# A change to a kernel

A Trainium2 kernel in raw Bass. Each change is traced through the code before it is run; then its result is given, and at the end why.

## The inputs

The reference program's inputs, by name, type and shape:

~~~text
x: float32 [6250, 128]
src: int32 [100000]
dst: int32 [100000]
edge_attr_16: float32 [100000, 16]
L0_gnn_Wq: float32 [128, 128]
L0_gnn_Wk: float32 [128, 128]
L0_gnn_Wv: float32 [128, 128]
L0_gnn_W0: float32 [128, 128]
L0_gnn_ln1_g: float32 [128]
L0_gnn_ln1_b: float32 [128]
L0_gnn_fc1_w: float32 [128, 512]
L0_gnn_fc1_b: float32 [512]
L0_gnn_fc2_w: float32 [512, 128]
L0_gnn_fc2_b: float32 [128]
L0_gnn_ln2_g: float32 [128]
L0_gnn_ln2_b: float32 [128]
L1_gnn_req_emb: float32 [1, 16]
L1_gnn_W1f: float32 [160, 128]
L1_gnn_b1f: float32 [128]
L1_gnn_W2f: float32 [128, 128]
L1_gnn_b2f: float32 [128]
L1_gnn_W1b: float32 [160, 128]
L1_gnn_b1b: float32 [128]
L1_gnn_W2b: float32 [128, 128]
L1_gnn_b2b: float32 [128]
L1_gnn_Wu: float32 [128, 128]
L1_gnn_bu: float32 [128]
L1_gnn_eps: float32 [1]
~~~

## The kernel

This version passes the check below. Parts that the changes do not touch are left out, as marked.

~~~python
from contextlib import ExitStack
import concourse.bass as bass
from concourse import mybir
F32 = mybir.dt.float32
BF16 = mybir.dt.bfloat16
I32 = mybir.dt.int32
ALU = mybir.AluOpType
ACT = mybir.ActivationFunctionType
AX_X = mybir.AxisListType.X
ds = bass.ds
P = 128
N = 6250
D = 128
E = 100000
H = 8
DH = D // H
FF = 512
FC = FF // P
EA = 16
HALF = E // 2
EPS = 1e-5
BIG = 1e30
AW = DH + 1
RW = H * AW
QKV = 3 * D
W = P
G = 14
CH = G * P
NW = N + W
PIECES = ((0, 4), (4, 3), (7, 4), (11, 3))
NP_ = len(PIECES)
PVA = 7
HW = H * G
RING = 4
TE = 112
NB0 = -(-E // CH)
ALL0 = (NB0 + 1) * CH
DB = CH + 2
DC = G + 2
LEAD = 2 * RING
ITERS0 = -(-(NB0 + N // W - LEAD) // RING)
assert RING * ITERS0 + LEAD + 4 <= TE <= P
BLK = -(-HALF // CH)
NB = 2 * BLK
# ... lines 45 to 47 left out
SKIP = NB * CH - (BASE1 + HALF)
HEAD1 = HALF - (CH - SKIP)
END1 = NB * CH
TF = 6
# ... lines 52 to 54 left out
EG = 7
KE = EG * EA
KR = KE - EA
EN = EG * D
NE = G // EG
MAGIC = 1.5 * 2 ** 23
FAR = 1e5
BASE = 8
LATE = 3 + 2 * (EG - 1)
EP, EQ = 80, 625
PT, PG = 49, 7
PGROUPS = PT // PG
PN = P * PT
FULL = N // PT
LAST = N - FULL * PT
assert PT == PG * PGROUPS and FULL == P - 1
WHOLE = 112
TAB = PN + W
def gnn_kernel(nc, x, src, dst, ea, wq, wk, wv, w0, ln1g, ln1b, fc1w, fc1b, fc2w, fc2b, ln2g, ln2b,
               req, w1f, b1f, w2f, b2f, w1b, b1b, w2b, b2b, wu, bu, eps, out):
    with ExitStack() as ctx:
        def dram(name, shape, dt):
            return nc.dram_tensor(name, shape, dt, kind="Internal").ap()
        def sb(name, shape, dt=F32):
            return ctx.enter_context(nc.sbuf_tensor(name, shape, dt))
        def sem(name):
            return ctx.enter_context(nc.semaphore(name))
# ... lines 82 to 94 left out
        ident = identw[:, 0:P]
        iota_row = sb("iota_row", [P, P])
        iota_col = sb("iota_col", [P, 1])
        ones = sb("ones", [P, P])
        w0_sb = sb("w0_sb", [P, D])
        fc1_sb = sb("fc1_sb", [P, FF])
        fc2_sb = sb("fc2_sb", [P, FC, D])
# ... lines 102 to 105 left out
        b2_row = sb("b2_row", [1, D])
# ... lines 107 to 122 left out
        ARENA = 32864
        arena = sb("arena", [P, ARENA])
        top = [0]
        def carve(n, start=None):
            if start is not None:
                top[0] = start
            a = arena[:, top[0]:top[0] + n]
            top[0] += n
            assert top[0] <= ARENA, top[0]
            return a
# ... lines 133 to 152 left out
        yb = carve(P + 1)
# ... lines 154 to 156 left out
        av = carve(D)
        uc = carve(2)
# ... lines 159 to 168 left out
        KVR = 3
# ... lines 170 to 176 left out
        FW = 2304
# ... lines 178 to 204 left out
        def node_buf(n):
            a = xs[:, used[0]:used[0] + n]
            used[0] += n
            assert used[0] <= PT * D
            return a
        xw = node_buf(RING * D)
# ... lines 211 to 214 left out
        h1Tr = node_buf(W)
        ffT = node_buf(FC * W)
# ... lines 217 to 220 left out
        sh = node_buf(RING * W)
# ... lines 222 to 232 left out
        ps = ctx.enter_context(nc.psum_tensor("ps", [P, 8 * 512], F32))
        def bank(b, n=1):
            return ps[:, b * 512:(b + n) * 512]
# ... lines 236 to 246 left out
        s_dv = sem("s_dv"); s_wq = sem("s_wq"); s_init = sem("s_init")
# ... lines 248 to 256 left out
        l_ra = sem("l_ra"); l_avT = sem("l_avT"); l_over = sem("l_over")
# ... lines 258 to 276 left out
        v3 = lambda a, b: a.rearrange("p (b c) -> p b c", b=b)
# ... lines 278 to 281 left out
        def bases(eng, *pairs):
            for s_, lag in pairs:
                eng.sem_inc(s_, BASE - lag)
        def counter(eng, name, start):
            c = eng.alloc_register(name)
            eng.reg_mov(c, start)
            return c
        def passes4(eng, one_pass, n, depth=3):
            for c in range(RING):
                one_pass(c, *(c - k if c >= k else None for k in range(depth + 1)))
            with eng.Fori(0, n) as i:
                for c in range(RING):
                    one_pass(c, *(i * RING + (c + RING - k) for k in range(depth + 1)))
            for c in range(depth):
                one_pass(c, *(n * RING + (c + RING - k) if k > c else None for k in range(depth + 1)))
        def passes8(eng, one_pass, n):
            for c in range(LEAD):
                one_pass(c % RING, *(c - k if c >= k else None for k in range(9)))
            with eng.Fori(0, n) as i:
                for c in range(RING):
                    one_pass(c, *(i * RING + (c + LEAD - k) for k in range(9)))
            for c in range(8):
                one_pass(c % RING, *(n * RING + (c + LEAD - k) if k > c else None for k in range(9)))
        def linker(eng, s_):
            made = eng.alloc_register("made")
            eng.reg_mov(made, 0)
            def link(ins, apart=False):
                ins.then_inc(s_, 1)
                eng.reg_add(made, made, 1)
                if apart:
                    eng.wait_ge(s_, 1)
                eng.wait_ge(s_, made)
            return link
        @block.sync
        def _(sp):
# ... lines 317 to 330 left out
            def store_rows(i):
                u = slots[i][0]
                sp.wait_ge(s_ca, acts(i * PG + PG - 1))
                sp.wait_ge(s_cv, vecs(i * PG + PG - 1))
                sp.dma_start(by_row(kvq_tab, i * PG, PG), kvst_s[:, u, :, :]).then_inc(s_kvo[u], 16)
            entry0 = lambda chunk, f, top_: sp.value_load(tab_sb[0][0:1, ds(chunk + f * TE, 1)], min_val=0, max_val=top_)
            by_lane = lambda a: a.rearrange("(p g) -> p g", g=G)
            def load_index(chunk, r):
                off = entry0(chunk, 0, NB * CH)
                sp.dma_start(v3(idx, RING)[:, r, :], by_lane(i0[ds(off, CH)])).then_inc(l_ix[r], 16)
            def load_heads(chunk, r):
                off = entry0(chunk, 0, NB * CH)
                sp.dma_start(v3(dcol, RING)[:, r, 0:G], by_lane(d0[ds(off, CH)])).then_inc(l_ld[r], 16)
                sp.dma_start(v3(dcol, RING)[:, r, G:DC], by_lane(d0[ds(off + G, CH)])[:, 0:2]).then_inc(l_ld[r], 16)
            def load_line(chunk):
                off = entry0(chunk, 0, NB * CH)
                sp.dma_start(dstb, d0[ds(off, DB)].rearrange("(a n) -> a n", a=1).to_broadcast([P, DB])).then_inc(l_db, 16)
            def load_queries(chunk, u):
                base = entry0(chunk, 1, N)
                sp.dma_start(v3(qwin, 2)[:, u, :], kvq_tab[ds(base, W), 2 * D:QKV]).then_inc(l_qw[u], 16)
            def first_loads():
                sp.wait_ge(s_tab0, 2)
                sp.wait_ge(s_arr, 16 * 3)
                sp.wait_ge(s_d0, 48)
                for c in range(RING):
                    off = sp.value_load(tab_sb[0][0:1, ds(c, 1)], min_val=0, max_val=NB * CH)
                    sp.dma_start(v3(idx, RING)[:, c, :], by_lane(i0[ds(off, CH)])).then_inc(l_ix[c], 16)
                    if c == 0:
                        sp.dma_start(dstb, d0[ds(off, DB)].rearrange("(a n) -> a n", a=1).to_broadcast([P, DB])).then_inc(l_db, 16)
                    if c < 2:
                        sp.dma_start(v3(dcol, RING)[:, c, 0:G], by_lane(d0[ds(off, CH)])).then_inc(l_ld[c], 16)
                        sp.dma_start(v3(dcol, RING)[:, c, G:DC], by_lane(d0[ds(off + G, CH)])[:, 0:2]).then_inc(l_ld[c], 16)
# ... lines 363 to 385 left out
            def load_features(chunk, r):
                base = entry0(chunk, 2, N - W)
                sp.dma_start(v3(xw, RING)[:, r, :], x[ds(base, W), :]).then_inc(l_xw[r], 16)
                lower = entry0(chunk, 3, W)
                sp.dma_start(v3(sh, RING)[:, r, :], moves[ds(lower, P), :]).then_inc(l_xw[r], 16)
            def store_y(chunk, u):
                base = entry0(chunk, 1, N)
                sp.wait_ge(s_init, 3)
                sp.wait_ge(n_ys, turned8)
                sp.wait_ge(s_init, 3)
                sp.wait_ge(n_yo, written)
                sp.sem_inc(n_yfree, 1)
                sp.dma_start(y_tab.rearrange("(n w) d -> n (w d)", w=2)[ds(base, W), :], v3(yst, 2)[:, u, :]).then_inc(n_yo, 16)
                sp.reg_add(written, written, 16)
            def load_chunk(chunk, r):
                off = sp.value_load(tab_sb[1][0:1, ds(TF * chunk, 1)], min_val=0, max_val=NB * CH)
                rows_at = sp.value_load(tab_sb[1][0:1, ds(TF * chunk + 5, 1)], min_val=0, max_val=E - CH)
                sp.dma_start(v3(eat, RING)[:, r, :], ea[ds(rows_at, CH), :].rearrange("(p g) f -> p (g f)", g=G)).then_inc(m_at[r], 16)
                sp.dma_start(v3(idx1, RING)[:, r, :], i1[ds(off, CH)].rearrange("(p g) -> p g", g=G)).then_inc(m_ix[r], 16)
                sp.dma_start(v3(dcol1, RING)[:, r, :], d1[ds(off, CH)].rearrange("(p g) -> p g", g=G)).then_inc(m_ld[r], 16)
            def sp_edges(r, new, a_, b_, c_, e_, f_, g_, h_, k_):
                u = r % 2
                if new is not None:
# ... lines 409 to 425 left out
                if b_ is not None:
                    sp.wait_ge(s_tab0, 3)
                    sp.wait_ge(s_move, 32)
                    if new is None:
                        sp.wait_ge(n_fc2, 1 if a_ is not None else 2)
                    elif g_ is not None:
                        sp.wait_ge(l_cd, seen)
                    load_features(b_, (r + 2) % RING)
                if k_ is not None:
# ... lines 435 to 446 left out
            def late_loads(c):
                if c == 0:
# ... lines 449 to 453 left out
                    sp.dma_start(fc1_sb[:, :], fc1w).then_inc(s_wn, 16)
                    sp.dma_start(fc2_sb[:, :, :], fc2w.rearrange("(c p) d -> p c d", p=P)).then_inc(s_wn, 16)
                if c == 1:
                    sp.wait_ge(s_tabo, 48)
# ... lines 458 to 460 left out
                    sp.dma_start(g2_rows[:, :], row(ln2g).to_broadcast([P, D])).then_inc(s_wn, 16)
                    sp.dma_start(b2_row[:, :], row(ln2b)).then_inc(s_wn, 16)
                    sp.dma_start(fc1b_sb[:, :], fc1b.rearrange("(c p) -> p c", p=P), allow_slow_non_contiguous=True).then_inc(s_wn, 16)
                    for k, t in enumerate((ln1g, ln1b, fc2b)):
                        sp.dma_start(ln1_cols[:, k:k + 1], t.rearrange("(p a) -> p a", a=1)).then_inc(s_wn, 16)
# ... lines 466 to 484 left out
            for r in range(RING):
                sp.wait_ge(s_init, 3)
                sp.wait_ge(l_ix[r], all_i)
                sp.wait_ge(l_ld[r], all_d if r < 2 else all_f)
            sp.wait_ge(s_init, 3)
            sp.wait_ge(l_db, all_l)
            sp.wait_ge(l_qw[0], all_e)
            sp.wait_ge(l_qw[1], all_e)
            sp.sem_inc(l_over, 1)
            sp.wait_ge(s_init, 3)
            sp.wait_ge(n_yo, written)
            sp.sem_inc(m_y, 1)
# ... lines 497 to 502 left out
            sp.sem_inc(f_dma, 32)
            def sp_msgs(r, new, a_, b_, c_):
                u = r % 2
                if new is not None:
# ... lines 507 to 528 left out
        def _(pool):
            g = nc.gpsimd
            g.memset(identw[:, :], 0.0).then_inc(s_const, 1)
            g.memset(ones[:, :], 1.0).then_inc(s_const, 1)
            pool.wait_ge(s_const, 2)
            g.affine_select(out=identw[:, :], in_=identw[:, :], compare_op=ALU.not_equal, fill=1.0, base=0,
                            pattern=[[-1, 2 * P]], channel_multiplier=1).then_inc(s_const, 1)
            g.iota(iota_row[:, :], [[1, P]], base=0, channel_multiplier=0, allow_small_or_imprecise_dtypes=True).then_inc(s_const, 1)
            g.iota(iota_col[:, :], [[0, 1]], base=0, channel_multiplier=1, allow_small_or_imprecise_dtypes=True).then_inc(s_const, 1)
            g.iota(iota_r, [[RING, 64]], base=0, channel_multiplier=0, allow_small_or_imprecise_dtypes=True).then_inc(s_const, 1)
            g.memset(fill, 0.0).then_inc(s_pool, 1)
            pool.wait_ge(s_pool, 1)
# ... lines 541 to 549 left out
            pool.dma_start(d0[1:1 + E].rearrange("(h p c) -> p h c", h=2, c=EQ), v3(dstf, 2)[0:EP]).then_inc(s_d0, 16)
            def by_edge(to, fills, halves):
                for a0, a1 in ((HALF, BASE1), (LAST1, LAST1 + SKIP), (END1, ALL1)):
                    pool.dma_start(one(to[a0:a1]), fills(a1 - a0)).then_inc(s_ea, 16)
                pool.dma_start(to[0:HALF].rearrange("(p c) -> p c", c=EQ), halves[0:EP, 0, :]).then_inc(s_ea, 16)
                full, part = divmod(HEAD1, EQ)
                pool.dma_start(to[BASE1:BASE1 + full * EQ].rearrange("(p c) -> p c", c=EQ), halves[0:full, 1, :]).then_inc(s_ea, 16)
                pool.dma_start(one(to[BASE1 + full * EQ:BASE1 + HEAD1]), halves[full:full + 1, 1, 0:part]).then_inc(s_ea, 16)
                rest = LAST1 + SKIP + EQ - part
                pool.dma_start(one(to[LAST1 + SKIP:rest]), halves[full:full + 1, 1, part:EQ]).then_inc(s_ea, 16)
                pool.dma_start(to[rest:END1].rearrange("(p c) -> p c", c=EQ), halves[full + 1:EP, 1, :]).then_inc(s_ea, 16)
            for k in range(2):
                pool.dma_start(moves[k * P:(k + 1) * P, :], identw[:, (1 - k) * P:(2 - k) * P]).then_inc(s_move, 16)
# ... lines 563 to 574 left out
            pool.dma_start(epsc[:, :], row(eps).to_broadcast([P, 1])).then_inc(s_w2, 16)
            pool.dma_start(reql[:, KE:KE + 1], req.rearrange("a f -> f a"), allow_slow_non_contiguous=True).then_inc(s_w2, 16)
            pool.dma_start(b2col[:, 0:1], b2f.rearrange("(p a) -> p a", a=1)).then_inc(s_w2, 16)
            pool.dma_start(b2col[:, 1:2], b2b.rearrange("(p a) -> p a", a=1)).then_inc(s_w2, 16)
# ... lines 579 to 581 left out
            g.memset(yb, -BIG)
            g.memset(penl, -BIG).then_inc(s_init, 1)
            pool.wait_ge(s_d0, 48)
            pool.wait_ge(s_arr, 16 * 3)
# ... lines 586 to 591 left out
            pool.sem_inc(s_init, 1)
            pool.wait_ge(s_init, 3)
            slot_free = counter(pool, "slot_free", BASE - RING + 1)
            landed = counter(pool, "landed", 16)
# ... lines 596 to 599 left out
            def gather_chunk(r):
                pool.wait_ge(s_init, 3)
                pool.wait_ge(l_ix[r], landed)
                pool.wait_ge(l_pvb, slot_free)
                for k, (s0, n) in enumerate(PIECES):
                    if k:
                        pool.wait_ge(s_init, 3)
                    if k == 1:
                        pool.wait_ge(l_agg, slot_free)
# ... lines 609 to 634 left out
            def gather_edges(r):
                pool.wait_ge(l_over, 4)
                pool.wait_ge(m_ix[r], landed)
                pool.wait_ge(m_agg, slot_free)
                for k, (s0, n) in enumerate(PIECES):
                    for t in range(s0, s0 + n):
                        g.indirect_dma_start(yg_s[:, r, t, :], None, y_tab,
                                             bass.IndirectOffsetOnAxis(ap=v3(idx1, RING)[:, r, t:t + 1], axis=0)).then_inc(m_g[r][k], 16)
                pool.reg_add(slot_free, slot_free, 1)
            def gather_ring():
                for r in range(RING):
                    gather_edges(r)
                pool.reg_add(landed, landed, 16)
# ... lines 648 to 652 left out
        def _(act):
            a = nc.scalar
            a.preload_act_table_set("natural_log_exp_and_others")
            def load_marks(at, start, n):
                starts = dst[start:start + n * CH].rearrange("(b c) -> c b", c=CH)[0:1, :]
                act.dma_start(marki[:, at:at + n], starts, allow_slow_non_contiguous=True).then_inc(s_mark, 16)
            def load_mark(at, start):
                act.dma_start(marki[:, at:at + 1], one(dst[start:start + 1])).then_inc(s_mark, 16)
# ... lines 661 to 669 left out
            def act_first(i):
                act.wait_ge(s_xTp, i + 1)
                a.activation(v3(xT, 2)[:, i % 2, :], bank(0, 2)[:, 0:PG * P], ACT.Copy).then_inc(s_xT, 1)
# ... lines 673 to 694 left out
            a.activation(dbu[:, :], bank(3)[0:2, 0:D], ACT.Copy).then_inc(s_wcp, 1)
            act.wait_ge(s_init, 3)
            n0 = act.value_load(iters_sb[0:1, 0:1], min_val=1, max_val=ITERS0)
            bases(act, (l_penl, 0), (l_paqc, 0), (l_e, 0), (l_cur, 0), (l_avT, 0), (l_sq, 0), (l_dd, 0))
# ... lines 699 to 716 left out
            def lane_masks(chunk, u):
                act.wait_ge(s_init, 3)
                act.wait_ge(l_db, landed_l)
                act.reg_add(landed_l, landed_l, 16)
# ... lines 721 to 729 left out
            def asked_from(chunk):
                return not (type(chunk) is int and chunk < 2)
            def penalties(u, r):
                act.wait_ge(l_dif, plus1)
                steps = v3(dif0, 2)[:, u, :]
                a.activation(v3(pen, RING)[:, r, :], steps, ACT.Copy, scale=-BIG)
                a.activation(v3(penl, RING)[:, r, 0:HW].rearrange("p (h g) -> p h g", h=H)[:, :, 1:G],
                             steps[:, None, 1:G].to_broadcast([P, H, G - 1]), ACT.Copy, scale=-BIG).then_inc(l_penl, 1)
                act.reg_add(plus1, plus1, 1)
            def unit(at):
                link(a.activation(lnv[at], mv[at][:, 1:2], ACT.Ln, bias=eps_ln[:, :]))
                return a.activation(rstd[at], lnv[at], ACT.Exp, scale=-0.5)
            def normalised(to, rows_, at):
                link(unit(at))
                link(a.activation(shift[at], neg[at], ACT.Identity, scale=rstd[at]))
                return a.activation(to, rows_, ACT.Identity, scale=rstd[at], bias=shift[at])
            def act_edges(r, new, a_, b_, c_, e_, f_, g_, h_, k_):
                u = r % 2
                if type(new) is int and new == 5:
                    act.wait_ge(n_b1, 1)
                    act.wait_ge(s_wn, 16 * 9)
                    for c in range(FC):
                        a.activation(fc1b_all[:, c:c + 1], bank(2)[:, c:c + 1], ACT.Identity, bias=fc1b_sb[:, c:c + 1]).then_inc(n_b1s, 1)
                    act.wait_ge(n_b1s, FC)
                    act.wait_ge(n_fc1, 2)
                if b_ is not None:
                    a.activation(v3(dcr, 2)[:, u, :], v3(dcol, RING)[:, (r + 2) % RING, 1:G + 1], ACT.Identity,
                                 bias=nj[0][:, ds(b_, 1)]).then_inc(l_dcr, 1)
                if c_ is not None:
                    a.activation(uc[:, 1 - u:2 - u], ucol[:, ds(c_, 1)], ACT.Copy)
                    act.wait_ge(l_agg, minus3)
                    a.activation(v3(cur, 2)[:, 1 - u, :], bank(5)[:, 0:RW], ACT.Copy).then_inc(l_cur, 1)
                if e_ is not None:
                    act.wait_ge(l_ra, minus4)
                    a.activation(aggT, bank(7)[:, 0:W], ACT.Copy).then_inc(l_avT, 1)
                if new is not None:
                    act.wait_ge(s_init, 3)
                    act.wait_ge(l_ld[r], landed_h)
                    heads = v3(dcol, RING)[:, r, :]
# ... lines 769 to 775 left out
                if g_ is not None or k_ is not None:
                    act.wait_ge(n_hTp, minus6)
                if g_ is not None:
                    a.activation(h1T, bank(3)[:, 0:W], ACT.Copy)
                    a.activation(h1Tr, bank(3)[:, 0:W], ACT.Identity, scale=ln1_cols[:, 0:1], bias=ln1_cols[:, 2:3]).then_inc(n_hT, 1)
                if k_ is not None:
                    a.activation(x1T, bank(3)[:, W:2 * W], ACT.Copy).then_inc(n_xT, 1)
                    a.activation(nodes[:, ds(base, W)], bank(3)[:, W:2 * W], ACT.Copy).then_inc(n_xn, 1)
                if b_ is not None:
                    if a_ is not None:
                        act.wait_ge(l_lr, minus1)
                    act.wait_ge(l_d, minus2)
                    a.activation(weights.rearrange("p (g h) -> p g h", g=G), dif.rearrange("p (h g) -> p g h", h=H), ACT.Exp)
                    a.activation(contrib_s[:, u, :, :, DH], dif.rearrange("p (h g) -> p g h", h=H), ACT.Exp)
                    a.activation(v3(fac, RING)[0:1, (r + 2) % RING, :], dcar[0:1, :], ACT.Exp).then_inc(l_e, 1)
                if h_ is not None:
                    act.wait_ge(n_v2, minus7)
                    unit(1).then_inc(n_s2, 1)
                if new is not None or e_ is not None:
                    act.wait_ge(n_emb, now)
                    if e_ is not None:
                        last = a.activation(v3(res, 2)[:, u, :], bank(7)[:, W:2 * W], ACT.Copy)
                    if new is not None:
                        last = a.activation(v3(paq, RING)[0:H, r, :], bank(7)[0:H, 2 * W:4 * W], ACT.Copy, scale=-BIG)
                    last.then_inc(n_res, 1)
                if g_ is not None:
                    act.wait_ge(n_fcp, minus6)
                    for c in range(FC):
                        last = a.activation(v3(ffT, FC)[:, c, :], bank(2)[:, c * W:(c + 1) * W], ACT.Relu, bias=fc1b_all[:, c:c + 1])
                    last.then_inc(n_f1s, 1)
                if k_ is not None:
                    act.wait_ge(n_yp, minus8)
                    act.wait_ge(n_yfree, stored_)
                    a.activation(v3(yst, 2)[:, u, :], bank(3)[:, 2 * W:4 * W], ACT.Copy).then_inc(n_ys, 1)
# ... lines 810 to 816 left out
                if h_ is not None:
                    act.wait_ge(n_v3, minus7)
                    normalised(x1, s3, 2).then_inc(n_x1, 1)
                for c in (now, minus1, minus2, minus3, minus4, minus5, minus6, minus7, minus8):
# ... lines 821 to 841 left out
            def act_rows(chunk, r, before):
                u = r % 2
                act.wait_ge(m_ld[r], landed_)
                act.wait_ge(m_hot, before)
                a.activation(dcr1, v3(dcol1, RING)[:, r, :], ACT.Identity, bias=nj[1][:, ds(chunk, 1)]).then_inc(m_dcr, 1)
                a.activation(v3(sel, 2)[:, u, :], way_sb[:, ds(chunk * 2, 2)], ACT.Copy).then_inc(m_sel, 1)
            def act_attr(u, made_):
                act.wait_ge(m_eTp, made_)
                a.activation(v3(eaT, 2)[0:KE, u, :], bank(4)[0:KE, 0:NE * P], ACT.Copy).then_inc(m_eT, 1)
            def act_relu(u, k):
                s0, n = PIECES[k]
                act.wait_ge(m_hid, mixed_)
                a.activation(yg_s[:, u, s0:s0 + n, :], yg_s[:, u, s0:s0 + n, :], ACT.Relu).then_inc(m_con, 1)
                act.reg_add(mixed_, mixed_, 1)
            def act_msgs(r, new, a_, b_, c_):
                u = r % 2
                if new is not None:
# ... lines 859 to 884 left out
        def _(pe):
# ... lines 886 to 889 left out
            pe.wait_ge(s_markf, 1)
            mm(bank(7)[:, 0:2 * NB], ones[0:1, :], markf).then_inc(s_markb, 1)
            def pe_first(i):
                pe.wait_ge(s_x[(i + 1) // 2], 16)
                if i == 0:
                    pe.wait_ge(s_xb[0], 32)
                if i == 1:
                    pe.wait_ge(s_xb[1], 16)
                if i:
                    pe.wait_ge(s_xT, i)
                for t in range(PG):
                    j = i * PG + t
                    last = tp(bank(0, 2)[:, t * P:(t + 1) * P], xs[:, j * D:(j + 1) * D], ident[:, :])
                last.then_inc(s_xTp, 1)
            def turn_table():
                pe.wait_ge(s_tab, 1)
                for f in range(2):
                    tp(bank(7)[0:1, (f + 1) * TE:(f + 2) * TE], tbe[0:TE, f:f + 1], ident[0:TE, 0:TE])
                mm(bank(7)[:, 3 * TE:4 * TE], ones[0:TE, :], diag[0:TE, :]).then_inc(s_turn, 1)
            pe_first(0)
            pe.wait_ge(s_wq, 2)
            for i in range(PGROUPS):
# ... lines 912 to 914 left out
                for t in range(PG):
                    j = i * PG + t
                    if j >= 5:
                        pe.wait_ge(*((s_ca, acts(j - 5)) if j % 2 else (s_cv, vecs(j - 5))))
                    mm(bank(2 + j % 5)[:, 0:QKV], v3(xT, 2)[:, i % 2, t * P:(t + 1) * P], wqkv[:, :]).then_inc(s_kv, 1)
                if i == 1:
                    turn_table()
# ... lines 922 to 937 left out
            for k in range(2):
                mm(bank(2)[:, k * D:(k + 1) * D], w2u[:, k * D:(k + 1) * D], w2wu[:, 2 * D:3 * D])
            mm(bank(3)[0:2, 0:D], b2col[:, :], w2wu[:, 2 * D:3 * D]).then_inc(s_wmm, 1)
            pe.wait_ge(s_init, 3)
            pe.wait_ge(s_wcp, 4)
            n0 = pe.value_load(iters_sb[0:1, 0:1], min_val=1, max_val=ITERS0)
# ... lines 944 to 963 left out
            def queries(u, k, again):
                s0, n = PIECES[k]
                if k == 0:
                    pe.wait_ge(s_init, 3)
                    pe.wait_ge(l_qw[u], window)
                    pe.wait_ge(l_hT, plus1)
                if again:
                    pe.wait_ge(l_prod, read_)
                    pe.reg_add(read_, read_, 1)
                for t in range(n):
                    last = mm(bank(k % 2)[:, t * D:(t + 1) * D], hotT_s[:, u, s0 + t, :], v3(qwin, 2)[:, u, :])
                last.then_inc(l_q, 1)
                if k == NP_ - 1:
                    pe.reg_add(plus1, plus1, 1)
                    if u:
                        pe.reg_add(window, window, 16)
            def pe_edges(r, new, a_, b_, c_, e_, f_, g_, h_, k_):
# ... lines 981 to 989 left out
                if type(new) is int and new == 6:
                    pe.wait_ge(n_fc1, 2)
                    pe.wait_ge(n_b1s, FC)
                if type(new) is int and new == 7:
                    pe.wait_ge(s_w4, 16 * LATE)
                if a_ is not None:
                    ends = ml_s[:, (r + 3) % RING, :, :]
                    pe.wait_ge(l_ml, minus1)
                    tp(left_right[0:H, 0:P], ends[:, :, G - 1], ident[:, :])
                    tp(left_right[0:H, P:2 * P], ends[:, :, 0], ident[:, :]).then_inc(l_lr, 1)
                if k_ is not None and not (type(k_) is int and k_ == 0):
                    pe.wait_ge(n_ys, minus9)
                if g_ is not None:
                    pe.wait_ge(n_n1, minus6)
                    last = tp(bank(3)[:, 0:W], h1n, ident[:, :])
                if k_ is not None:
                    pe.wait_ge(n_x1, minus8)
                    last = tp(bank(3)[:, W:2 * W], x1, ident[:, :])
                if g_ is not None or k_ is not None:
                    last.then_inc(n_hTp, 1)
                if new is not None:
                    queries(u, 2, True)
                if e_ is not None:
                    pe.wait_ge(l_avT, minus4)
                    mm(seven[:, W:2 * W], aggT, w0_sb[:, :], start=True, stop=False)
                    pe.wait_ge(s_init, 3)
                    pe.wait_ge(l_xw[r], seen_x)
                    last = mm(seven[:, W:2 * W], v3(sh, RING)[:, r, :], v3(xw, RING)[:, r, :], start=False, stop=True)
                    if r == RING - 1:
                        pe.reg_add(seen_x, seen_x, 32)
                if new is not None:
                    pe.wait_ge(l_dd, now)
                    for j in range(2):
                        last = mm(seven[0:H, (2 + j) * W:(3 + j) * W], dd[:, j:j + 1].to_broadcast([P, H]), ident[:, :])
                if new is not None or e_ is not None:
                    last.then_inc(n_emb, 1)
                if g_ is not None:
                    pe.wait_ge(n_hT, minus6)
                    for c in range(FC):
                        last = mm(bank(2)[:, c * W:(c + 1) * W], fc1_sb[:, c * P:(c + 1) * P], h1T)
                    last.then_inc(n_fcp, 1)
                if new is not None:
                    queries(u, 3, True)
                if k_ is not None:
                    pe.wait_ge(n_xT, minus8)
                    pe.wait_ge(n_xn, minus8)
                    mm(bank(3)[:, 2 * W:4 * W], x1T, w1x[:, :]).then_inc(n_yp, 1)
                if b_ is not None:
                    pe.wait_ge(l_hot, minus2)
                    if c_ is not None:
                        pe.wait_ge(l_cur, minus3)
                    pe.wait_ge(l_pva, minus2)
                    for t in range(G):
                        if t == PVA:
                            pe.wait_ge(l_pvb, minus2)
                        last = mm(sums, hot_s[:, u, t, :], contrib_s[:, u, t * RW:(t + 1) * RW], start=(t == 0), stop=(t == G - 1))
                    last.then_inc(l_agg, 1)
                if new is not None:
                    queries(w, 0, True)
                drains = new is None
                pe.wait_ge(s_init, 3)
                if h_ is not None and (a_ is not None or not drains):
                    pe.wait_ge(n_s3, minus7)
                if b_ is not None:
                    pe.wait_ge(l_d, minus2)
                if c_ is not None:
                    pe.wait_ge(l_av, minus3)
                if a_ is not None:
                    pe.wait_ge(l_xy, minus1)
                    tp(six[:, 0:H], xb[0:H, 0:P], ident[0:H, 0:H])
                    last = tp(six[:, H:2 * H], yb[0:H, 1:P + 1], ident[0:H, 0:H])
                if c_ is not None:
                    last = mm(six[0:1, 2 * H:2 * H + RW], uc[:, w:w + 1], cur_s[:, w, :])
                    if new is not None or e_ is not None:
                        pe.wait_ge(n_res, now)
                    tp(seven[:, 0:W], av, ident[:, :]).then_inc(l_ra, 1)
                if drains and (a_ is not None or c_ is not None):
                    last.then_inc(l_cd, 1)
                if g_ is not None:
                    to = bank(u) if drains else six
                    if drains and h_ is not None:
                        pe.wait_ge(s_init, 3)
                        pe.wait_ge(n_s3, minus8)
                    mm(to[:, 3 * W:4 * W], v3(sh, RING)[:, (r + 2) % RING, :], v3(xw, RING)[:, (r + 2) % RING, :], start=True, stop=False)
                    mm(to[:, 3 * W:4 * W], ones[0:1, :], b2_row[0:1, :], start=False, stop=True)
                    pe.wait_ge(n_f1s, minus6)
                    for c in range(FC):
                        mm(to[:, 2 * W:3 * W], v3(ffT, FC)[:, c, :], fc2_sb[:, c, :], start=(c == 0), stop=False)
                    last = mm(to[:, 2 * W:3 * W], h1Tr, ident[:, :], start=False, stop=True)
                    if drains:
                        last.then_inc(n_fc2, 1)
                if not drains and (a_ is not None or c_ is not None or g_ is not None):
                    last.then_inc(l_cd, 1)
                if new is not None:
                    queries(w, 1, True)
                for c in (now, minus1, minus2, minus3, minus4, minus6, minus7, minus8, minus9):
                    pe.reg_add(c, c, 1)
            for k in range(2):
                queries(0, k, False)
            passes8(pe, pe_edges, n0)
            mm(bank(1)[0:1, 0:1], ones[:, 0:1], ones[:, 0:1]).then_inc(l_over, 1)
            pe.wait_ge(l_over, 4)
            pe.wait_ge(s_w3, 32)
            pe.wait_ge(s_w4, 16 * LATE)
            pe.wait_ge(s_tabi, 48)
            n1 = pe.value_load(iters_sb[0:1, 1:2], min_val=1, max_val=ITERS1)
            bases(pe, (m_eTp, 0), (m_u, 0), (m_agg, 0), (f_o, 0), (f_tp, 0))
            last_ = counter(pe, "pe_last", BASE)
            pe.reg_mov(now, BASE + 1)
            prev = counter(pe, "pe_prev", BASE - 1)
            older = counter(pe, "pe_older", BASE - 2)
            ahead = counter(pe, "pe_ahead", BASE + 2)
            third = counter(pe, "pe_third", BASE + 3)
            piece_ = counter(pe, "pe_piece", BASE + 1)
            landed_ = counter(pe, "pe_landed", 16)
            eat_s, eaT_s = v3(eat, RING), v3(eaT, 2)
            yg_s = yg.rearrange("p (u g d) -> p u g d", u=RING, g=G)
            hot1_s = hot1.rearrange("p (u g n) -> p u g n", u=2, g=G)
            def attr_T(r):
                pe.wait_ge(m_at[r], landed_)
                for k in range(NE):
                    last = tp(bank(4)[0:KE, k * P:(k + 1) * P], eat_s[:, r, k * KE:(k + 1) * KE], ident[:, :])
                last.then_inc(m_eTp, 1)
            def attr(u, j, way):
                s0, n = PIECES[j]
                k, a0 = divmod(s0, EG)
                mm(bank(j)[:, 0:n * D], eaT_s[:, u, k * P:(k + 1) * P], w1blk[:, ds(way + a0 * D, n * D)]).then_inc(m_u, 1)
            def pe_msgs(r, new, a_, b_, c_):
                u = r % 2
                w = 1 - u
                if new is not None:
                    way = pe.value_load(tab_sb[1][0:1, ds(TF * (new + 1) + 3, 1)], min_val=0, max_val=EN)
                    pe.wait_ge(m_hot, now)
                    pe.wait_ge(m_sel, now)
                    mm(bank(6 + u)[0:2, W:2 * W], v3(sel, 2)[:, u, :], v3(hsum, 2)[:, u, :])
                    for k, (s0, n) in enumerate(PIECES):
# ... lines 1126 to 1134 left out
                if a_ is not None:
# ... lines 1136 to 1142 left out
                    mm(to, w2u[:, 2 * D:3 * D], nodes[:, ds(base, W)], start=False, stop=False)
                    mm(to, dbu[:, :], deg[0:2, ds(base, W)], start=False, stop=True).then_inc(f_o, 1)
                if b_ is not None:
                    pe.wait_ge(f_x, prev)
                    if c_ is not None:
                        pe.wait_ge(f_out, older)
                    tp(bank(5)[:, 0:D], outT, ident[:, :]).then_inc(f_tp, 1)
                if new is not None:
                    if r == 1:
# ... lines 1152 to 1157 left out
            way = pe.value_load(tab_sb[1][0:1, 3:4], min_val=0, max_val=EN)
            pe.wait_ge(m_eT, now)
            for j in range(NP_):
                attr(0, j, way)
# ... lines 1162 to 1166 left out
        def _(dve):
# ... lines 1168 to 1272 left out
            dve.wait_ge(s_wq, 3)
            dve.wait_ge(s_init, 3)
            n0 = dve.value_load(iters_sb[0:1, 0:1], min_val=1, max_val=ITERS0)
            now = counter(dve, "dve_now", BASE + 1)
# ... lines 1277 to 1295 left out
            def steps(u, r):
                dve.wait_ge(s_init, 3)
                dve.wait_ge(l_ld[r], landed_h)
                tt(v3(dif0, 2)[:, u, :], dcol_s[:, r, 1:DC], dcol_s[:, r, 0:DC - 1], ALU.subtract).then_inc(l_dif, 1)
                if r == RING - 1:
                    dve.reg_add(landed_h, landed_h, 32)
            def scores(r, k):
                s0, n = PIECES[k]
                keys = kv_s[:, r, s0:s0 + n, 0:D]
                dve.wait_ge(l_g[r][k], landed4 if n == 4 else landed3)
                dve.wait_ge(l_q, piece_)
                tt(keys, v3(bank(k % 2)[:, 0:n * D], n), keys, ALU.mult).then_inc(l_prod, 1)
                dve.wait_ge(l_prod, piece_)
                done = v.tensor_reduce(sco_s[:, r, :].rearrange("p (h g) -> p g h", h=H)[:, s0:s0 + n, :],
                                       keys.rearrange("p g (h w) -> p g h w", h=H), AX_X, ALU.add)
                if k == NP_ - 1:
                    link(done)
                dve.reg_add(piece_, piece_, 1)
            def local_max(r):
                fl, pl = mx[0], penl_s[:, r, :]
                dve.wait_ge(l_penl, now)
                link(scan(fl, pl[:, 0:HW], sco_s[:, r, :], -BIG, op0=ALU.add, op1=ALU.max))
                scan(ml_s[:, r, ::-1], pl[:, HW:0:-1], fl[:, ::-1], -BIG, op0=ALU.add, op1=ALU.max).then_inc(l_ml, 1)
            def across(r):
                pa, qa = paq_s[0:H, r, 0:P], paq_s[0:H, r, P:2 * P]
                dve.wait_ge(l_lr, minus1)
                dve.wait_ge(n_res, minus1)
                link(v.tensor_copy(xb[0:H, 0:1], xb[0:H, P:P + 1]))
                scan(xb[0:H, 1:P + 1], pa, bank(4)[0:H, 0:P], xb[0:H, 0:1], op0=ALU.add, op1=ALU.max)
                scan(yb[0:H, 0:P][:, ::-1], qa[:, ::-1], bank(4)[0:H, P:2 * P][:, ::-1], -BIG, op0=ALU.add, op1=ALU.max).then_inc(l_xy, 1)
            def differences(r):
                pl, pn, sc, mb = penl_s[:, r, :], pen_s[:, r, :], sco_s[:, r, :], ml_s[:, r, :]
                m1, m2 = mx[1], mx[2]
                left, right = bank(6)[:, 0:H], bank(6)[:, H:2 * H]
                dve.wait_ge(l_cd, minus2)
                link(stt(byh(mb)[:, :, 0], left, pn[:, 0:1], byh(mb)[:, :, 0], ALU.add, ALU.max))
                link(scan(m1, pl[:, 0:HW], mb, -BIG, op0=ALU.add, op1=ALU.max))
                link(stt(byh(m1)[:, :, G - 1], right, pn[:, G:G + 1], byh(m1)[:, :, G - 1], ALU.add, ALU.max))
                link(scan(m2[:, ::-1], pl[:, HW:0:-1], m1[:, ::-1], -BIG, op0=ALU.add, op1=ALU.max))
                tt(dif, sc, m2, ALU.subtract)
                stt(dcar[0:1, :], left[0:1, :], pn[0:1, 0:1], byh(m2)[0:1, :, 0], ALU.add, ALU.subtract).then_inc(l_d, 1)
            def averages(u, r, c_):
                sums = cur_s[:, u, :].rearrange("p (h w) -> p h w", h=H)
                dve.wait_ge(l_cur, minus3)
                if not (type(c_) is int and c_ == 0):
                    dve.wait_ge(l_ra, minus4)
                    dve.wait_ge(l_cd, minus2)
                    link(stt(ctmp[0:1, :].rearrange("p (h w) -> p h w", h=H), bank(6)[0:1, 2 * H:2 * H + RW].rearrange("p (h w) -> p h w", h=H),
                             hot_s[0:1, u, 0, 0:1], fac_s[0:1, r, :, None].to_broadcast([1, H, AW]), ALU.mult, ALU.mult))
                    link(tt(cur_s[0:1, u, :], cur_s[0:1, u, :], ctmp[0:1, :], ALU.add))
                link(ts(rden, sums[:, :, DH], 1e-9, None, ALU.add))
                link(v.reciprocal(rden, rden))
                tt(av.rearrange("p (h w) -> p h w", h=H), sums[:, :, 0:DH], rden[:, :, None].to_broadcast([P, H, DH]), ALU.mult).then_inc(l_av, 1)
            def masks(u):
                dve.wait_ge(l_dcr, minus2)
                tt(hot_s[:, u, :, :], columns[:, None, :].to_broadcast([P, G, P]), dcr_s[:, u, :, None].to_broadcast([P, G, P]),
                   ALU.is_equal).then_inc(l_hot, 1)
            def weighted(u, r):
                for s0, s1, done in ((0, PVA, l_pva), (PVA, G, l_pvb)):
                    tt(contrib_s[:, u, s0:s1, :, 0:DH], kv_s[:, r, s0:s1, D:2 * D].rearrange("p g (h w) -> p g h w", h=H),
                       weights.rearrange("p (g h) -> p g h", g=G)[:, s0:s1, :, None].to_broadcast([P, s1 - s0, H, DH]), ALU.mult).then_inc(done, 1)
            def moments(at, rows_):
                link(v.bn_stats(stat[at], rows_), apart=True)
                return v.bn_aggr(mv[at], stat[at])
            def dve_edges(r, new, a_, b_, c_, e_, f_, g_, h_, k_):
                u = r % 2
                if type(new) is int and new == 5:
                    dve.wait_ge(n_b1, 1)
                    dve.wait_ge(s_wn, 16 * 9)
                    ts(fc1_sb[:, :], fc1_sb[:, :], ln1_cols[:, 0:1], None, ALU.mult).then_inc(n_fc1, 1)
                    tt(ln1_cols[:, 2:3], ln1_cols[:, 2:3], ln1_cols[:, 1:2], ALU.add).then_inc(n_fc1, 1)
                from_six = new is not None or a_ is not None
                ffo = bank(6) if from_six else bank(1 - u)
                def first_moments():
                    dve.wait_ge(n_res, minus1)
                    if not (type(f_) is int and f_ == 0):
                        dve.wait_ge(n_n1, minus6)
                    link(moments(0, v3(res, 2)[:, 1 - u, :]))
                    ts(neg[0], mv[0][:, 0:1], -1.0, None, ALU.mult).then_inc(n_v1, 1)
                def second_centred():
                    if from_six:
                        dve.wait_ge(l_cd, minus2)
                    else:
                        dve.wait_ge(n_fc2, drained)
                        dve.reg_add(drained, drained, 1)
                    moments(1, ffo[:, 2 * W:3 * W]).then_inc(n_v2, 1)
                    dve.wait_ge(n_v2, minus7)
                    stt(tq, ffo[:, 2 * W:3 * W], mv[1][:, 0:1], g2_rows[:, :], ALU.subtract, ALU.mult).then_inc(n_tq, 1)
                def second_sum():
                    dve.wait_ge(n_tq, minus7)
                    dve.wait_ge(n_s2, minus7)
                    if not (type(h_) is int and h_ == 0):
                        dve.wait_ge(n_x1, minus8)
                    stt(s3, tq, rstd[1], ffo[:, 3 * W:4 * W], ALU.mult, ALU.add).then_inc(n_s3, 1)
                    dve.wait_ge(n_s3, minus7)
                    link(moments(2, s3))
                    ts(neg[2], mv[2][:, 0:1], -1.0, None, ALU.mult).then_inc(n_v3, 1)
                if new is None:
                    if b_ is not None:
                        dve.wait_ge(l_agg, minus4)
                        if a_ is not None:
                            dve.wait_ge(l_lr, minus1)
                        masks(u)
                        differences((r + 2) % RING)
                        dve.wait_ge(l_e, minus2)
                        weighted(u, (r + 2) % RING)
                    if a_ is not None:
                        across((r + 3) % RING)
                    if h_ is not None:
                        second_centred()
                    if c_ is not None:
                        averages(1 - u, (r + 1) % RING, c_)
                    if f_ is not None:
                        first_moments()
                    if h_ is not None:
                        second_sum()
                else:
                    scores(r, 0)
                    if b_ is not None:
                        differences((r + 2) % RING)
                    if f_ is not None:
                        first_moments()
                    scores(r, 1)
                    if h_ is not None:
                        second_centred()
                    steps(1 - u, (r + 1) % RING)
                    if b_ is not None:
                        dve.wait_ge(l_e, minus2)
                        if a_ is not None:
                            dve.wait_ge(l_lr, minus1)
                        masks(u)
                        weighted(u, (r + 2) % RING)
                    if h_ is not None:
                        second_sum()
                    if a_ is not None:
                        across((r + 3) % RING)
                    if c_ is not None:
                        averages(1 - u, (r + 1) % RING, c_)
                if new is not None:
                    scores(r, 2)
                    scores(r, 3)
                    local_max(r)
                    if r == RING - 1:
                        dve.reg_add(landed4, landed4, 16 * 4)
                        dve.reg_add(landed3, landed3, 16 * 3)
                for c in (now, minus1, minus2, minus3, minus4, minus6, minus7, minus8):
                    dve.reg_add(c, c, 1)
            steps(0, 0)
            passes8(dve, dve_edges, n0)
            v.memset(mark[:, 0:1], 0.0).then_inc(l_over, 1)
            dve.wait_ge(l_over, 4)
            dve.wait_ge(s_tabi, 48)
            n1 = dve.value_load(iters_sb[0:1, 1:2], min_val=1, max_val=ITERS1)
            bases(dve, (m_hot, 0), (m_hid, 0), (m_acc, 0), (f_x, 0), (f_var, 0), (f_out, 0))
            last_ = counter(dve, "dve_last", BASE)
            dve.reg_mov(now, BASE + 1)
            next_ = counter(dve, "dve_next", BASE + 2)
            prev = counter(dve, "dve_prev", BASE - 1)
            older = counter(dve, "dve_older", BASE - 2)
            block_ = counter(dve, "dve_block", BASE + 1)
            stored = counter(dve, "dve_stored", 16)
            yg_s = yg.rearrange("p (u g d) -> p u g d", u=RING, g=G)
            hot1_s = hot1.rearrange("p (u g n) -> p u g n", u=2, g=G)
            columns1 = bank(5)[:, D:D + W]
            link(v.tensor_copy(columns1, iota_row[:, :]))
            def dve_hot(u, formed):
                dve.wait_ge(m_dcr, formed)
                link(tt(hot1_s[:, u, :, :], columns1[:, None, :].to_broadcast([P, G, W]), dcr1[:, :, None].to_broadcast([P, G, W]),
                        ALU.is_equal))
                v.tensor_reduce(v3(hsum, 2)[:, u, :], hot1_s[:, u, :, :].rearrange("p g n -> p n g"), AX_X, ALU.add).then_inc(m_hot, 1)
            def hidden_rows(u, j):
                s0, n = PIECES[j]
                dve.wait_ge(m_g[u][j], landed4 if n == 4 else landed3)
                dve.wait_ge(m_u, block_)
                rows_ = yg_s[:, u, s0:s0 + n, :]
                tt(rows_, v3(bank(j)[:, 0:n * D], n), rows_, ALU.add).then_inc(m_hid, 1)
                dve.reg_add(block_, block_, 1)
            def dve_msgs(r, new, a_, b_, c_):
                u = r % 2
                w = 1 - u
# ... lines 1476 to 1514 left out
_INS = ['x', 'src', 'dst', 'edge_attr_16', 'L0_gnn_Wq', 'L0_gnn_Wk', 'L0_gnn_Wv', 'L0_gnn_W0', 'L0_gnn_ln1_g',
# ... lines 1516 to 1518 left out
_OUTS = [((6250, 128), 'float32')]
def kernel(**inputs):
# ... lines 1521 to 1526 left out
    for name in _INS:
        a = _np.ascontiguousarray(inputs[name])
        arrays[f"in_{name}_dram"] = a
        args.append(nc.dram_tensor(f"in_{name}_dram", a.shape, _mybir.dt.from_np(a.dtype), kind="ExternalInput").ap())
    for i, (shape, dtype) in enumerate(_OUTS):
        dt = _mybir.dt.from_np(_np.dtype(dtype))
        args.append(nc.dram_tensor(f"out_{i}_dram", shape, dt, kind="ExternalOutput").ap())
# ... lines 1534 to 1538 left out
~~~

## The check

Each version is built for the chip and then run in the instruction-level simulator with its race detector on. The run must end, and the outputs must be finite and agree with the reference within bounds. A version can fail by a data race, a semaphore race, a deadlock, NaN or inf, wrong values, a read of memory that it has not written, or a refusal by the build. The simulator fills memory that was never written with NaN and refuses most reads of bytes that still belong to an earlier tile.

## Change 1, to the kernel above

~~~diff
--- before.py
+++ after.py
@@ -1034,6 +1034,31 @@
                     pe.wait_ge(n_xT, minus8)
                     pe.wait_ge(n_xn, minus8)
                     mm(bank(3)[:, 2 * W:4 * W], x1T, w1x[:, :]).then_inc(n_yp, 1)
+                drains = new is None
+                def fc2(to):
+                    mm(to[:, 3 * W:4 * W], v3(sh, RING)[:, (r + 2) % RING, :], v3(xw, RING)[:, (r + 2) % RING, :], start=True, stop=False)
+                    mm(to[:, 3 * W:4 * W], ones[0:1, :], b2_row[0:1, :], start=False, stop=True)
+                    pe.wait_ge(n_f1s, minus6)
+                    for c in range(FC):
+                        mm(to[:, 2 * W:3 * W], v3(ffT, FC)[:, c, :], fc2_sb[:, c, :], start=(c == 0), stop=False)
+                    return mm(to[:, 2 * W:3 * W], h1Tr, ident[:, :], start=False, stop=True)
+                def carry():
+                    mm(six[0:1, 2 * H:2 * H + RW], uc[:, w:w + 1], cur_s[:, w, :])
+                    if new is not None or e_ is not None:
+                        pe.wait_ge(n_res, now)
+                    tp(seven[:, 0:W], av, ident[:, :]).then_inc(l_ra, 1)
+                if not drains:
+                    pe.wait_ge(s_init, 3)
+                    if h_ is not None:
+                        pe.wait_ge(n_s3, minus7)
+                    if b_ is not None:
+                        pe.wait_ge(l_d, minus2)
+                    if c_ is not None:
+                        pe.wait_ge(l_av, minus3)
+                    if g_ is not None:
+                        fc2(six)
+                    if c_ is not None:
+                        carry()
                 if b_ is not None:
                     pe.wait_ge(l_hot, minus2)
                     if c_ is not None:
@@ -1046,40 +1071,26 @@
                     last.then_inc(l_agg, 1)
                 if new is not None:
                     queries(w, 0, True)
-                drains = new is None
                 pe.wait_ge(s_init, 3)
-                if h_ is not None and (a_ is not None or not drains):
-                    pe.wait_ge(n_s3, minus7)
-                if b_ is not None:
-                    pe.wait_ge(l_d, minus2)
-                if c_ is not None:
-                    pe.wait_ge(l_av, minus3)
+                if drains:
+                    if h_ is not None and a_ is not None:
+                        pe.wait_ge(n_s3, minus7)
+                    if b_ is not None:
+                        pe.wait_ge(l_d, minus2)
+                    if c_ is not None:
+                        pe.wait_ge(l_av, minus3)
                 if a_ is not None:
                     pe.wait_ge(l_xy, minus1)
                     tp(six[:, 0:H], xb[0:H, 0:P], ident[0:H, 0:H])
-                    last = tp(six[:, H:2 * H], yb[0:H, 1:P + 1], ident[0:H, 0:H])
-                if c_ is not None:
-                    last = mm(six[0:1, 2 * H:2 * H + RW], uc[:, w:w + 1], cur_s[:, w, :])
-                    if new is not None or e_ is not None:
-                        pe.wait_ge(n_res, now)
-                    tp(seven[:, 0:W], av, ident[:, :]).then_inc(l_ra, 1)
-                if drains and (a_ is not None or c_ is not None):
-                    last.then_inc(l_cd, 1)
-                if g_ is not None:
-                    to = bank(u) if drains else six
-                    if drains and h_ is not None:
-                        pe.wait_ge(s_init, 3)
-                        pe.wait_ge(n_s3, minus8)
-                    mm(to[:, 3 * W:4 * W], v3(sh, RING)[:, (r + 2) % RING, :], v3(xw, RING)[:, (r + 2) % RING, :], start=True, stop=False)
-                    mm(to[:, 3 * W:4 * W], ones[0:1, :], b2_row[0:1, :], start=False, stop=True)
-                    pe.wait_ge(n_f1s, minus6)
-                    for c in range(FC):
-                        mm(to[:, 2 * W:3 * W], v3(ffT, FC)[:, c, :], fc2_sb[:, c, :], start=(c == 0), stop=False)
-                    last = mm(to[:, 2 * W:3 * W], h1Tr, ident[:, :], start=False, stop=True)
-                    if drains:
-                        last.then_inc(n_fc2, 1)
-                if not drains and (a_ is not None or c_ is not None or g_ is not None):
-                    last.then_inc(l_cd, 1)
+                    tp(six[:, H:2 * H], yb[0:H, 1:P + 1], ident[0:H, 0:H]).then_inc(l_cd, 1)
+                if drains:
+                    if c_ is not None:
+                        carry()
+                    if g_ is not None:
+                        if h_ is not None:
+                            pe.wait_ge(s_init, 3)
+                            pe.wait_ge(n_s3, minus8)
+                        fc2(bank(u)).then_inc(n_fc2, 1)
                 if new is not None:
                     queries(w, 1, True)
                 for c in (now, minus1, minus2, minus3, minus4, minus6, minus7, minus8, minus9):
@@ -1339,7 +1350,6 @@
                 dve.wait_ge(l_cur, minus3)
                 if not (type(c_) is int and c_ == 0):
                     dve.wait_ge(l_ra, minus4)
-                    dve.wait_ge(l_cd, minus2)
                     link(stt(ctmp[0:1, :].rearrange("p (h w) -> p h w", h=H), bank(6)[0:1, 2 * H:2 * H + RW].rearrange("p (h w) -> p h w", h=H),
                              hot_s[0:1, u, 0, 0:1], fac_s[0:1, r, :, None].to_broadcast([1, H, AW]), ALU.mult, ALU.mult))
                     link(tt(cur_s[0:1, u, :], cur_s[0:1, u, :], ctmp[0:1, :], ALU.add))
@@ -1387,6 +1397,7 @@
                     if not (type(h_) is int and h_ == 0):
                         dve.wait_ge(n_x1, minus8)
                     stt(s3, tq, rstd[1], ffo[:, 3 * W:4 * W], ALU.mult, ALU.add).then_inc(n_s3, 1)
+                def third_moments():
                     dve.wait_ge(n_s3, minus7)
                     link(moments(2, s3))
                     ts(neg[2], mv[2][:, 0:1], -1.0, None, ALU.mult).then_inc(n_v3, 1)
@@ -1409,6 +1420,7 @@
                         first_moments()
                     if h_ is not None:
                         second_sum()
+                        third_moments()
                 else:
                     scores(r, 0)
                     if b_ is not None:
@@ -1419,6 +1431,10 @@
                     if h_ is not None:
                         second_centred()
                     steps(1 - u, (r + 1) % RING)
+                    if c_ is not None:
+                        averages(1 - u, (r + 1) % RING, c_)
+                    if h_ is not None:
+                        second_sum()
                     if b_ is not None:
                         dve.wait_ge(l_e, minus2)
                         if a_ is not None:
@@ -1426,11 +1442,9 @@
                         masks(u)
                         weighted(u, (r + 2) % RING)
                     if h_ is not None:
-                        second_sum()
+                        third_moments()
                     if a_ is not None:
                         across((r + 3) % RING)
-                    if c_ is not None:
-                        averages(1 - u, (r + 1) % RING, c_)
                 if new is not None:
                     scores(r, 2)
                     scores(r, 3)
~~~

### Trace

1. The diff, hunk by hunk.
 - PE hunk 1: in `pe_edges`, helpers `fc2(to)` and `carry()` are defined. For `not drains`, the waits on n_s3, l_d and l_av, then `fc2(six)` and `carry()`, move ahead of the `sums` matmuls (banks 6 and 7).
 - PE hunk 2: the tail keeps these waits only for drains. l_cd now sits on the second transpose into `six[:, H:2 * H]`, under `if a_ is not None`. Drains run carry and `fc2(bank(u))` after that.
 - DVE hunk 3: `averages` loses `dve.wait_ge(l_cd, minus2)`.
 - DVE hunks 4 and 5: `third_moments` is split from `second_sum`; drains call both.
 - DVE hunks 6 and 7: in a full pass `averages` and `second_sum` move before `masks`/`weighted`; `third_moments` follows them.

2. Counter meaning. `now` starts at BASE+1 and rises once a pass, so in pass p `now` = BASE+1+p and, as the waits are consistent with it, minusK = `now` minus K. l_agg minus3 on ACT is then the previous pass's sum, l_ra minus4 the previous pass's carry, and l_cd minus2 the previous pass's l_cd (its first increment is in pass 1, giving BASE+p-1 before pass p). Let M be the chunk count: passes 0 to M-1 have `new`, and drains are M to M+7. In `passes8`, drain c=0 (pass M) has a_, b_, c_; c=1 (pass M+1) has b_, c_ but no a_; c=2 has c_ only of these three.

3. Does the earlier PE work deadlock a full pass? PE now needs n_s3 minus7, l_d and l_av before the sums. DVE `averages` needs l_cur minus3 (ACT, after the previous pass's l_agg) and l_ra minus4 (previous pass). `second_sum` needs n_s2, which ACT gives after l_e, and n_x1 minus8 from the previous pass. ACT's l_e needs l_lr (PE, at the top of the pass) and l_d. `scores(r, 1)` uses queries issued earlier; `queries(u, 2)` and `(u, 3)` wait for products 0 and 1, both ahead of `averages` on DVE. n_f1s needs n_fcp, which PE issued before. n_res `now` needs n_emb, also before. Nothing here waits on l_agg of the same pass. No cycle in the printed lines.

4. First trips. Pass 0: a_, c_, g_ are None, so no l_cd before or after the change. Pass 1: a_ = 0, one l_cd. Pass 3: c_ = 0, `averages` skips its l_ra branch, carry raises l_ra once. Pass 6: `fc2(six)` starts. In every full pass from 1 on, a_ exists, so l_cd still rises exactly once. The counts match.

5. Does l_cd still cover fc2 and carry in a full pass? They are issued before the two transposes. The Trainium skill's TensorE page says matmuls start and complete in program order, so the increment on the last transpose follows both. `second_centred`, `differences` and SP's `l_cd, seen` are served. `averages` without l_cd: the carry matmul precedes the l_ra transpose on PE, and in a full pass `differences` has already waited l_cd on DVE. Closed for full passes.

6. Bank 6 against DVE readers in the same full pass. PE waits n_s3 (after `second_sum`), l_d (after `differences`) and l_av (after `averages`) before `fc2(six)`. All DVE reads of bank 6 in that pass precede these. `third_moments` reads s3, not PSUM. `uc`, `cur_s` and `av` are ready through l_cur and l_av; `av` is rewritten next pass only after l_ra minus4. Accumulation: fc2's two groups are issued one after the other, and each stops before carry's matmul clears bits; no group is left open. Bank 7: carry waits n_res `now` before `tp(seven[:, 0:W] ...)`. Closed.

7. DVE moves. `averages(1 - u, ...)` reads hot_s slot 1-u while `masks(u)` writes slot u, so their order does not matter. `third_moments` keeps its wait on n_s3, and n_v3 is still given before the pass ends. Closed.

8. Drain counts. Old l_cd also rose in passes M+1 and M+2 (c_ without a_). Now it stops after pass M at BASE+M. Printed waits: `differences` in pass M+1 asks BASE+M, which is reached. `second_centred` uses l_cd only while `from_six`, last in pass M with BASE+M-1. `averages` no longer asks. SP's printed l_cd wait needs `new`. No starved wait is printed.

9. Drain order in pass M. Old text: `last = mm(six[0:1, 2 * H:2 * H + RW] ...)` and then `last.then_inc(l_cd, 1)`, so l_cd followed carry. New text: `tp(six[:, H:2 * H], ...).then_inc(l_cd, 1)`, then `if drains: if c_ is not None: carry()`. Hence carry's matmul writes bank 6, partition 0, columns 16 to 151, after l_cd has been signalled. In pass M+1 DVE runs `masks(u)`, then `differences`, whose only PSUM gate is `dve.wait_ge(l_cd, minus2)`, and reads `bank(6)[:, 0:H]` and `bank(6)[:, H:2 * H]`, partition 0 included.

10. Does something else order pass M's carry before those reads? DVE first waits l_agg minus4 = BASE+M-2, the sum of pass M-1, before the carry. `masks` waits l_dcr minus2. ACT issues that at the top of pass M+1, and its printed waits in pass M (l_ra minus4, l_d, n_v2, n_emb, n_fcp, n_yp, n_v3) name work at or before PE's pass M embeddings, or DVE work. l_lr is skipped since a_ is None. l_ra of pass M, which would cover the carry, is waited by DVE only in `averages`, after `differences`. ACT waits it after l_dcr. n_fc2 is waited in `second_centred`, also after. ACT's left-out lines are not guessed at. No printed line orders the pair.

11. Is that a fault with disjoint columns? The PSUM page of the Trainium skill says a TensorE write and a VectorE read of one bank and quadrant collide even at disjoint columns, and that guarding must be by bank and quadrant, not address. Here both touch bank 6, quadrant 0. In time, DVE spends `third_moments` and a 1792-element `masks` in between, so an actual overlap is unlikely; but that is duration, not order, and the pair is unordered for a race detector that follows waits. The kernel elsewhere waits for just such bank sharing (n_res before the bank 7 transpose).

12. Later drains. Pass M+2's `averages` reads bank 6 after l_ra of pass M+1, which follows that carry; PE's pass M+2 carry waits l_av. `fc2(bank(u))` keeps its n_s3 minus8 wait and its n_fc2. Closed.

13. Weighing. Full passes hold by PE order and the moved waits; no hang, count error or stale value was found. One fault remains: in the first drain pass l_cd leads the carry write to bank 6, and the next pass's `differences` reads that bank on l_cd alone. A race on bank 6 is forecast, with the chance left that the real gap in time lets it through.

Verdict before the run: it fails with a data race (chance of passing: 33 in 100).

### Result

The version failed with a data race.

~~~text
PsumBankConflict: PSUM bank conflict (core 0): DVE READ(ps) and the earlier PE WRITE(ps) both use PSUM bank 6, partitions 0-31, and nothing orders them: the earlier instruction is PE instruction #2930 and engine DVE is only synchronized with PE instructions through #2929.
Prior Instruction I-6946 :  PE Matmult out=[dt.float32@ps_set+3088:[[4096, 1], [1, 136]]] in=[dt.float32@arena_set+30854:[[32864, 128], [1, 136]], dt.float32@arena_set+31263:[[32864, 128], [1, 1]]] start_tensor_calc=True stop_tensor_calc=True tile_size=(128, 32) tile_position=(0, 0) 
Current Instruction I-9682 : DVE TensorScalarPtr wait:S[l_cd]>=R[DVE_dve_minus2] out=[dt.float32@arena_set+29860:[[32864, 128], [14, 8]]] in=[dt.float32@ps_set+3072:[[4096, 128], [1, 8]], dt.float32@arena_set+27585:[[32864, 128], [1, 1]], dt.float32@arena_set+29860:[[32864, 128], [14, 8]]] op0=AluOpType.add reverse0=False op1=AluOpType.max reverse1=False apply_transpose=False is_tensor_scalar_addr=False is_scalar_tensor_tensor=True is_tensor_tensor_scan=False negate_second_output=False  update:S[s_dv]++1
~~~

## Trying a fix

Step 9 found this fault: PE #2930 is the drain `carry()` matmul (`ps_set+3088`, 136 columns of bank 6), #2929 the transpose that raises `l_cd`, and I-9682 the first read in `differences`. Carry has to precede that increment, as it does in full passes.

~~~diff
--- before.py
+++ after.py
@@ -1080,4 +1080,5 @@
                     if c_ is not None:
                         pe.wait_ge(l_av, minus3)
+                        carry()
                 if a_ is not None:
                     pe.wait_ge(l_xy, minus1)
@@ -1085,6 +1086,4 @@
                     tp(six[:, H:2 * H], yb[0:H, 1:P + 1], ident[0:H, 0:H]).then_inc(l_cd, 1)
                 if drains:
-                    if c_ is not None:
-                        carry()
                     if g_ is not None:
                         if h_ is not None:
~~~

In pass M the `l_cd` increment now follows carry in PE order, so the wait in `differences` covers both. The count of `l_cd` is unchanged. The increment now also follows the `n_res` wait, but ACT's printed path to `n_res` needs no `l_cd` of the same pass. Passes M+1 and M+2 read carry's columns after `l_ra`. The risk left is a second fault in later drains or in the message phase, which the first stop hid. Chance of passing: 86 in 100.

The patched version passed the check.

The run confirms that no unordered access to bank 6 is left and that no later fault appeared; the patched version was not run on a chip. The patch cures the fault and keeps the full-pass reordering. It gives up one overlap: in pass M the two transposes and `l_cd` now stand behind carry and its `n_res` wait. The code shows another place, which was not run: a wait on `l_ra` at `minus4` before the drains' `differences`.

## Why change 1 failed

The deciding rule, from the message and the PSUM page of the Trainium skill, is that PSUM is guarded by bank and quadrant, not column. In this drain pass the first kernel ran carry after the two transposes and put `last.then_inc(l_cd, 1)` on carry's matmul.

On a chip an overlap in time would raise `PSUM_COLLISION` and could corrupt the read. DVE runs `masks` first, so an overlap looks unlikely; not run.

The trace in hindsight. The forecast was right, and by the real cause. Steps 9 and 10 decided it, and step 11 gave the bank rule.

One side claim in step 10 is false: the ACT waits "name work at or before PE's pass M embeddings". `n_fcp` and `n_yp` are raised after `n_emb` in `pe_edges`. Both still precede carry, so the finding stands. The step's list of ACT's printed waits in pass M also leaves out `l_agg`, `l_lr`, `n_hTp` and `n_yfree`; the message shows that none of them covers carry.

The counts in steps 2, 4, 8 and 10 recompute correctly, among them BASE+M for `l_cd` and BASE+M-2 for `l_agg`.

Step 10 set the left-out ACT lines aside. The message settles that doubt: DVE had no later synchronization with PE. It also settles step 13's doubt about the gap in time: the checker judges order. The pass of the patched version bears out steps 3, 5 to 8 and 12 as far as the check reaches: no second fault stood behind the first.

To carry over. When a semaphore increment moves to an earlier matmul, list every later write into the same PSUM bank and quadrant that the old increment covered, drain passes included. Check that each VectorE or ScalarE access, read or write, that relied on that semaphore is still ordered after those writes, even at disjoint columns.
